# A change to a kernel

A Trainium2 kernel in raw Bass. Each change is traced through the code before it is run; then its result is given, and at the end why.

## The inputs

From the reference program:

~~~python
kernel_name = 'mk_adj_ffn_d2_adj_r2_697c00'
~~~

The reference program's inputs, by name, type and shape:

~~~text
x: float32 [2048, 256]
adj: float32 [2048, 2048]
L0_ffn_gate_w: float32 [64, 256]
L0_ffn_w1: float32 [64, 256, 128]
L0_ffn_w3: float32 [64, 256, 128]
L0_ffn_w2: float32 [64, 128, 256]
L0_ffn_sw1: float32 [256, 256]
L0_ffn_sw3: float32 [256, 256]
L0_ffn_sw2: float32 [256, 256]
L1_gnn_W_sa: float32 [256, 256]
L1_gnn_a_sa: float32 [1, 512]
L1_gnn_W_gcnb: float32 [256, 256]
L1_gnn_b_gcnb: float32 [256]
L1_gnn_Wa: float32 [1, 512]
L1_gnn_ba: float32 [1]
L1_gnn_Wb: float32 [1, 512]
L1_gnn_bb: float32 [1]
L1_ffn_Wg: float32 [256, 8]
L1_ffn_W1: float32 [8, 256, 256]
L1_ffn_b1: float32 [8, 256]
L1_ffn_W2: float32 [8, 256, 256]
L1_ffn_b2: float32 [8, 256]
L1_ffn_gamma: float32 [8, 256]
L1_ffn_beta: float32 [8, 256]
~~~

## The kernel

This version passes the check below. Parts that the changes do not touch are left out, as marked.

~~~python
from contextlib import ExitStack
import concourse.bass as bass
from concourse import mybir
P = 128
N = 2048
D = 256
NT = N // P
DC = D // P
E0, H0, CAP = 64, 128, 512
E1, H1 = 8, 256
TOPK = 2
ROUTE_SCALE = 2.5
EPS = 1e-5
PAIRS = N * TOPK
# ... lines 15 to 20 stand in the diff
ALU, ACT = mybir.AluOpType, mybir.ActivationFunctionType
X = mybir.AxisListType.X
class Chain:
    def __init__(self, eng, sem):
        self.eng, self.sem, self.base, self.n, self.per = eng, sem, 0, 0, None
    def link(self, ins):
        self.n += 1
        ins.then_inc(self.sem, 1)
        self.eng.wait_ge(self.sem, self.base + self.n)
    def enter(self, turn, per):
        self.start, self.per = self.base + self.n, per
        self.base, self.n = self.start + (turn - 1) * per, 0
    def leave(self, turns):
        assert self.n == self.per, (self.n, self.per)
        self.base, self.n, self.per = self.start + (turns - 1) * self.per, 0, None
def rolled(eng, turns, body, chain=None, per=0):
    body(0)
    with eng.Fori(1, turns) as i:
        if chain:
            chain.enter(i, per)
        body(i)
        if chain:
            chain.leave(turns)
# ... lines 44 to 49 stand in the diff
        def sb(name, shape, dt=F32):
            return ctx.enter_context(nc.sbuf_tensor(name, shape, dt))
        def sem(name):
            return ctx.enter_context(nc.semaphore(name))
# ... lines 54 to 56 left out
        TT = [T0, T1]
        table = [dram("table0", (P * T0, 1), I32), dram("table1", (P * T1, 1), I32)]
        y_dram = [dram("y0_dram", (T0 * P, D)), dram("y1_dram", (T1 * P, D))]
# ... lines 60 to 70 left out
        wm = sb("wm", [P, U, 3 * D])
        xg = sb("xg", [P, U, D])
        y_sb = sb("y_sb", [P, U, D])
# ... lines 74 to 81 left out
        gate_sb = sb("gate_sb", [P, DC, E0])
        sw13_sb = sb("sw13_sb", [P, DC, 2 * D])
        sw2_sb = sb("sw2_sb", [P, DC, D])
        wc_sb = sb("wc_sb", [P, DC, 2 * DA])
        wv_sb = sb("wv_sb", [P, DC, 2])
        wsaT_sb = sb("wsaT_sb", [P, DC, D])
        acol_sb = sb("acol_sb", [P, DC, 2])
        wab_sb = sb("wab_sb", [P, DC, 4])
        slw = sb("slw", [P, DC, P])
        bab_sb = sb("bab_sb", [P, 2])
        bgcn_sb = sb("bgcn_sb", [P, D])
        wg1_sb = sb("wg1_sb", [P, DC, E1])
        b1_sb = sb("b1_sb", [P, E1, DC])
# ... lines 95 to 128 left out
        tot = sb("tot", [P, 4, E0])
        toti = sb("toti", [P, E0], I32)
        slot = sb("slot", [P, TOPK, NT])
        slot_i = sb("slot_i", [P, TOPK, NT], I32)
        sp_i = sb("sp_i", [P, TOPK, NT], I32)
        sp_f = sb("sp_f", [P, TOPK, NT])
        sq_f = sb("sq_f", [P, TOPK, NT])
        addr = sb("addr", [P, TOPK, NT], I32)
        back = sb("back", [P, TOPK, NT], I32)
        wts = sb("wts", [P, TOPK, NT])
        ws = sb("ws", [P, 4, NT])
        et_f = sb("et_f", [P, 1])
# ... lines 141 to 152 stand in the diff
        s = {n: sem(n) for n in names}
        x_in = [sem(f"x_in{i}") for i in range(4)]
        adj4_in = [sem(f"adj4_in{i}") for i in range(4)]
        adj_in = [sem(f"adj_in{i}") for i in range(2)]
        xn_out = [sem(f"xn_out{i}") for i in range(2)]
# ... lines 158 to 164 stand in the diff
        block = ctx.enter_context(nc.Block())
        tiled = [a.rearrange("(t p) d -> t p d", p=P) for a in xn_dram]
        y_tiled = [a.rearrange("(t p) d -> t p d", p=P) for a in y_dram]
        CONSTS = 12
        @block.sync
        def _(sp):
            def load_adj(t, dst, signal):
                sp.dma_start(dst, adjb[bass.ds(t, 1), :, :].rearrange("a p n -> (a p) n")).then_inc(signal, 16)
            load_adj(0, adj4[0], adj4_in[0])
            for q in range(4):
# ... lines 175 to 180 stand in the diff
                    load_adj(4 * i + u + 4, adj4[u], adj4_in[u])
            sp.wait_ge(s["zero_in"], 1)
            for l in range(2):
                sp.dma_start(table[l].rearrange("(p t) a -> p (t a)", p=P), zero_i[:, 0:TT[l]]).then_inc(s["w_in"], 16)
            def store_rows(layer):
                with sp.Fori(0, NT // 2) as i:
                    for half in range(2):
                        sp.wait_ge(s["ln_ready"], 2 * NT * layer + 2 * i + half + 1)
                        sp.dma_start(tiled[layer][bass.ds(2 * i + half, 1), :, :].rearrange("a p n -> (a p) n"), xn_t[:, half, :]).then_inc(xn_out[half], 16)
            def routed(layer):
                sp.wait_ge(s["rt_ready"], layer + 1)
                sp.dma_start(et_row[layer][0:1, :], et_i[0:TT[layer], 0:1]).then_inc(s["et_in"], 16)
                sp.wait_ge(s["scat"], 16 * TOPK * NT * (layer + 1))
                sp.dma_start(tab[layer][:, :], table[layer].rearrange("(p t) a -> p (t a)", p=P)).then_inc(s["tabled"], 16)
# ... lines 195 to 215 stand in the diff
            with sp.Fori(0, NT // 2 - 1) as i:
                for half in range(2):
                    sp.wait_ge(s["e_ready"], 2 * i + half + 1)
                    sp.wait_ge(s["pa_done"], 2 * i + half + 1)
                    load_adj(2 * i + half + 2, adj_buf[:, half, :], adj_in[half])
            sp.wait_ge(s["pe_done"], NT)
            sp.dma_start(gam_bc, gamma.rearrange("e d -> (e d)").partition_broadcast(P).rearrange("p (e d) -> p e d", e=E1)).then_inc(s["gb_in"], 16)
            sp.dma_start(bet_bc, beta.rearrange("e d -> (e d)").partition_broadcast(P).rearrange("p (e d) -> p e d", e=E1)).then_inc(s["gb_in"], 16)
            sp.dma_start(b2_sb, b2.rearrange("(a e) d -> a e d", a=1)).then_inc(s["gb_in"], 16)
            store_rows(1)
# ... lines 226 to 232 stand in the diff
                             xs[:, bass.ds(i, 1), :].rearrange("p a d -> p (a d)")).then_inc(s["out_done"], 16)
            sp.wait_ge(s["out_done"], 16 * NT)
        @block.gpsimd
        def _(pool):
            own = Chain(pool, s["pool_ch"])
            own.link(pool.memset(ident[:, :], 0.0))
            own.link(pool.memset(tri_b[:, :], 1.0))
            own.link(pool.affine_select(out=ident[:, :], in_=ident[:, :], compare_op=ALU.not_equal, fill=1.0, base=0,
                                        pattern=[[-1, P]], channel_multiplier=1))
            own.link(pool.affine_select(out=tri_b[:, :], in_=tri_b[:, :], compare_op=ALU.is_gt, fill=0.0, base=0,
                                        pattern=[[1, P]], channel_multiplier=-1))
            own.link(pool.memset(ones_b[:, :], 1.0))
            own.link(pool.memset(ones_e[:, :], 1.0))
            own.link(pool.memset(ones_f[:, :], 1.0))
            own.link(pool.iota(iota_e[:, :], pattern=[[1, E0]], base=0, channel_multiplier=0, allow_small_or_imprecise_dtypes=True))
            own.link(pool.iota(tile_no[:, :], pattern=[[0, 1]], base=0, channel_multiplier=1, allow_small_or_imprecise_dtypes=True))
            own.link(pool.iota(tok[:, :], pattern=[[P, NT]], base=0, channel_multiplier=1))
            own.link(pool.memset(eps_sb[:, :], EPS))
# ... lines 251 to 256 stand in the diff
                pool.tensor_tensor(inc_buf[:, half, :], inc_buf[:, half, :], adj4[u], ALU.add).then_inc(s["inc_ready"], 1)
            with pool.Fori(0, NT // 4) as i:
                for u in range(4):
                    add_adj(4 * i + u, u)
            def scatter_tokens(layer):
                pool.wait_ge(s["w_in"], 32)
                pool.wait_ge(s["addr_ready"], layer + 1)
                for t in range(NT):
                    for k in range(TOPK):
# ... lines 266 to 291 stand in the diff
                        at = NT * TOPK * layer + n
                        if n >= U:
                            pool.wait_ge(back_used, at - U + 1)
# ... lines 295 to 315 stand in the diff
                act.activation(rstd[:, :], mv[:, :, 1], ACT.Sqrt, bias=eps_sb[:, 0:1]).then_inc(s["rstd_ready"], 1)
            sqrt_var(1)
            def sqrt_count(t, half, reused):
                act.wait_ge(s["count_done"], t + 1)
                if reused:
                    wait(act, s["head_ready"], t - 1)
                act.activation(nrm[:, half, :], bank[half][:, 0:P], ACT.Sqrt).then_inc(s["nrm_ready"], 1)
# ... lines 323 to 328 left out
            act.wait_ge(s["inc_ready"], NT)
# ... lines 330 to 332 left out
            def copy_T(g, t, half, full):
                act.wait_ge(s["tr_done"], g + 2)
                wait(act, s["proj_done"], g)
                src = bank[4 + half][:, 0:D].rearrange("p (c n) -> p c n", c=DC)
                if full:
                    act.activation(xT[:, :, bass.ds(t * P, P)], src, ACT.Copy)
                act.activation(xT_t[:, half, :, :], src, ACT.Copy).then_inc(s["xts_ready"], 1)
# ... lines 340 to 344 left out
            act.sem_inc(s["proj_done"], 1)
            copies_T(0, True)
            act.wait_ge(s["proj_done"], NT + 1)
            act.activation(lg[:, 0:NT // 2, :], bank[6][:, :].rearrange("p (t e) -> p t e", e=E0), ACT.Copy).then_inc(s["lg_ready"], 1)
            act.activation(lg[:, NT // 2:NT, :], bank[7][:, :].rearrange("p (t e) -> p t e", e=E0), ACT.Copy).then_inc(s["lg_ready"], 1)
# ... lines 350 to 357 left out
            def copy_x(layer, t, half, reused):
                act.wait_ge(m[layer]["tr_done"], t + 1)
                if reused:
                    act.wait_ge(m[layer]["h_done"], t - 1)
                act.activation(xT_t[:, half, :, :], bank[half][:, 0:D].rearrange("p (c n) -> p c n", c=DC), ACT.Copy).then_inc(m[layer]["x_ready"], 1)
            def tanh_z(t, half, reused):
                act.wait_ge(m[0]["h_done"], t + 1)
# ... lines 365 to 383 stand in the diff
            for t in range(NT):
                act.wait_ge(s["stats_ready"], 2 + t + 1)
                act.activation(rstd[:, t:t + 1], mv[:, t, 1:2], ACT.Sqrt, bias=eps_sb[:, 0:1]).then_inc(s["rstd_ready"], 1)
# ... lines 387 to 395 left out
            def gates(t, half):
                act.wait_ge(s["pa_done"], t + 1)
                wait(act, s["o_ready"], t)
                for k in range(2):
                    act.activation(att[:, half, k:k + 1], bank[2 + half][:, D + k:D + k + 1], ACT.Tanh, scale=0.5,
                                   bias=vab[:, bass.ds(t, 1), k]).then_inc(s["at_t"], 1)
            def tanh_o(t, half):
                act.wait_ge(s["o_ready"], t + 1)
                wait(act, s["x3_done"], t)
# ... lines 405 to 418 left out
            act.wait_ge(s["proj_done"], 3 * NT + 1)
# ... lines 420 to 422 left out
            def copy_w1(t, half, reused):
                e = act.value_load(et_row[1][0:1, bass.ds(t, 1)], min_val=0, max_val=E1 - 1)
                if reused:
                    act.wait_ge(m[1]["h_done"], t - 1)
                act.activation(w1_t[:, half, :], w1_sb[:, bass.ds(e, 1), :].rearrange("p a n -> p (a n)"), ACT.Copy).then_inc(m[1]["wt_ready"], 1)
            def relu_h(t, half, reused):
                e = act.value_load(et_row[1][0:1, bass.ds(t, 1)], min_val=0, max_val=E1 - 1)
                act.wait_ge(m[1]["h_done"], t + 1)
                if reused:
                    wait(act, m[1]["y_done"], t - 1)
                for c in range(DC):
                    act.activation(g_t[:, half, c, :], bank[2 + half][:, c * P:(c + 1) * P], ACT.Relu,
                                   bias=b1_sb[:, bass.ds(e, 1), c]).then_inc(m[1]["g_ready"], 1)
# ... lines 436 to 439 left out
            act.wait_ge(s["const_in"], 16 * CONSTS)
# ... lines 441 to 451 left out
            turns = (T1 - 2) // U
# ... lines 453 to 460 left out
        def _(dve):
            own = Chain(dve, s["dve"])
            link = own.link
            dve.sem_inc(s["tr_done"], 1)
            dve.wait_ge(s["consts"], 1)
            def normalise(dst, t):
                return dve.tensor_scalar(dst, xs[:, t, :], mv[:, t, 0:1], rstd[:, t:t + 1], ALU.subtract, ALU.mult)
            def mask_adj(t, turn, u):
                dve.wait_ge(adj4_in[u], 16 * turn + 16)
                wait(dve, s["count_done"], t - 1)
                dve.tensor_scalar(mask[:, u % 2, :], adj4[u], 0.0, None, ALU.is_gt).then_inc(s["mask_ready"], 1)
# ... lines 472 to 480 left out
            last.then_inc(s["stats_ready"], 1)
            dve.wait_ge(s["rstd_ready"], 1)
# ... lines 483 to 486 left out
            def heads(t, u, reused):
                half = u % 2
                dve.wait_ge(s["nrm_ready"], t + 1)
                if reused:
                    wait(dve, s["prod_done"], t - 1)
                link(dve.tensor_scalar(nrm[:, half, :], nrm[:, half, :], 1e-12, None, ALU.max))
                link(dve.reciprocal(nrm[:, half, :], nrm[:, half, :]))
                dve.scalar_tensor_tensor(out=inc_buf[:, half, :].rearrange("p (t i) -> p t i", i=P),
                                         in0=adj4[u].rearrange("p (t i) -> p t i", i=P), scalar=0.0,
                                         in1=nrm[:, half, :].unsqueeze(1).to_broadcast([P, NT, P]),
                                         op0=ALU.is_gt, op1=ALU.mult).then_inc(s["head_ready"], 1)
            def passed():
                dve.sem_inc(s["waits_passed"], 1)
# ... lines 500 to 505 left out
            def finish_rows(t, half):
                dve.wait_ge(s["prod_done"], t + 1)
                link(dve.reciprocal(rden[:, half:half + 1], bank[2 + half][:, D:D + 1]))
                row = xs[:, bass.ds(t, 1), :].rearrange("p a d -> p (a d)")
                dve.scalar_tensor_tensor(out=row, in0=bank[2 + half][:, 0:D], scalar=rden[:, half:half + 1], in1=row,
                                         op0=ALU.mult, op1=ALU.add).then_inc(s["x1_done"], 1)
                dve.wait_ge(s["x1_done"], t + 1)
# ... lines 513 to 529 left out
            dve.sem_inc(s["stats_ready"], 1)
            def normalise_tiles(phase, layer):
                link(dve.reciprocal(rstd[:, :], rstd[:, :]))
                def two(i):
                    for half in range(2):
                        t = 2 * i + half
                        g = NT * phase + t
                        wait(dve, s["tr_done"], g)
                        wait(dve, xn_out[half], 16 * (NT // 2) * layer + 16 * i)
                        dve.tensor_scalar(xn_t[:, half, :], xs[:, bass.ds(t, 1), :].rearrange("p a d -> p (a d)"),
                                          mv[:, bass.ds(t, 1), 0], rstd[:, bass.ds(t, 1)], ALU.subtract, ALU.mult).then_inc(s["ln_ready"], 1)
                rolled(dve, NT // 2, two)
            dve.wait_ge(s["rstd_ready"], 2)
            normalise_tiles(0, 0)
            def route(layer):
                E, T = (E0, T0) if layer == 0 else (E1, T1)
# ... lines 546 to 553 left out
                dve.sem_inc(s["sc_ready"], 1)
# ... lines 555 to 566 left out
                dve.sem_inc(s["cnt_ready"], 1)
# ... lines 568 to 582 left out
                tt = bank[5][:, 256:256 + E]
                if layer == 0:
                    link(dve.tensor_scalar(tot[:, 0, 0:E], tt, float(CAP), float(P - 1), ALU.min, ALU.add))
                else:
                    link(dve.tensor_scalar(tot[:, 0, 0:E], tt, float(P - 1), None, ALU.add))
                link(dve.tensor_copy(toti[:, 0:E], tot[:, 0, 0:E]))
                link(dve.tensor_scalar(toti[:, 0:E], toti[:, 0:E], 7, None, ALU.arith_shift_right))
                link(dve.tensor_copy(tot[:, 1, 0:E], toti[:, 0:E]))
                link(dve.tensor_tensor_scan(tot[:, 2, 0:E], ones_e[:, 0:E], tot[:, 1, 0:E], 0.0, ALU.mult, ALU.add))
                link(dve.tensor_tensor(tot[:, 3, 0:E], tot[:, 2, 0:E], tot[:, 1, 0:E], ALU.subtract))
# ... lines 593 to 598 stand in the diff
                        pos = bank[6 + b][:, :].rearrange("p (t e) -> p t e", e=E)
                        h = slice(b * NT // 2, (b + 1) * NT // 2)
                        last = dve.tensor_scalar(rt1[:, h, :], pos, float(CAP), DROPPED, ALU.is_ge, ALU.mult)
                    link(last)
                    for b in range(2):
                        pos = bank[6 + b][:, :].rearrange("p (t e) -> p t e", e=E)
# ... lines 605 to 607 left out
                else:
                    link(dve.tensor_copy(rt1[:, :, 0:E], bank[7][:, 0:NT * E].rearrange("p (t e) -> p t e", e=E)))
# ... lines 610 to 639 left out
            def gate_h(t, half, reused):
                dve.wait_ge(m[0]["th_ready"], t + 1)
                link(dve.scalar_tensor_tensor(out=av[:, half, 0:P], in0=th[:, half, 0:P], scalar=1.0, in1=bank[2 + half][:, 0:P], op0=ALU.add, op1=ALU.mult))
                if reused:
# ... lines 644 to 664 stand in the diff
            link(dve.tensor_copy(wc_sb[:, :, DA + D:2 * DA], wab_sb[:, :, 0:2]))
            link(dve.tensor_copy(wv_sb[:, :, :], wab_sb[:, :, 2:4]))
            dve.sem_inc(s["gnn_in"], 1)
            def combine(layer, t):
                for k in range(TOPK):
                    n = TOPK * t + k
                    dve.wait_ge(back_in[n % U], 16 * (n // U + 1) + 16 * (TOPK * NT // U) * layer)
                    dve.scalar_tensor_tensor(out=xs[:, t, :], in0=xg[:, n % U, :], scalar=wts[:, k, t:t + 1], in1=xs[:, t, :],
                                             op0=ALU.mult, op1=ALU.add).then_inc(back_used, 1)
                    dve.wait_ge(back_used, NT * TOPK * layer + n + 1)
            def norm_t(t):
                dve.wait_ge(s["rstd_ready"], 2 + t + 1)
                link(dve.reciprocal(rstd[:, t:t + 1], rstd[:, t:t + 1]))
                dve.wait_ge(s["tr_done"], NT + t)
                dve.wait_ge(xn_out[t % 2], 16 * (NT // 2))
                normalise(xn_t[:, t % 2, :], t).then_inc(s["ln_ready"], 1)
            def keep_proj(t):
                half = t % 2
                dve.wait_ge(s["proj_done"], 1 + NT + t + 1)
# ... lines 684 to 688 left out
            for t in range(NT):
                combine(0, t)
                link(dve.bn_stats(st6[:, t, :], xs[:, t, :]))
                dve.bn_aggr(mv[:, t, :], st6[:, t, :]).then_inc(s["stats_ready"], 1)
# ... lines 693 to 704 left out
            def attention(t, turn, half, reused):
                dve.wait_ge(s["e_exp"], t + 1)
                dve.wait_ge(adj_in[half], 16 * turn + 16)
# ... lines 708 to 749 left out
            dve.sem_inc(s["stats_ready"], 1)
            dve.wait_ge(s["rstd_ready"], 2 + NT + 1)
            normalise_tiles(2, 1)
            route(1)
            def stats_y(t, u):
                half = u % 2
                dve.wait_ge(m[1]["y_done"], t + 1)
# ... lines 757 to 759 left out
                dve.bn_aggr(mvl[:, half, :], st6l[:, half, :]).then_inc(m[1]["var_ready"], 1)
            def norm_y(t, u, turn):
                half = u % 2
# ... lines 763 to 769 stand in the diff
            dve.wait_ge(s["et_in"], 32)
            dve.wait_ge(s["gb_in"], 48)
            stats_y(0, 0)
            turns = (T1 - 2) // U
# ... lines 774 to 777 left out
            rolled(dve, turns, expert_turn1, own, 4 * U)
            for t in range(U * turns + 1, T1):
# ... lines 780 to 782 left out
            for t in range(NT):
                combine(1, t)
                dve.sem_inc(s["x3_done"], 1)
        @block.tensor
        def _(pe):
            pe.wait_ge(s["consts"], 1)
            def count(t, half, reused):
                pe.wait_ge(s["mask_ready"], t + 1)
                if reused:
                    pe.wait_ge(s["nrm_ready"], t - 1)
                for j in range(NT):
                    last = pe.matmul(bank[half][:, 0:P], ones_b[:, :], mask[:, half, j * P:(j + 1) * P], start=(j == 0), stop=(j == NT - 1))
                last.then_inc(s["count_done"], 1)
# ... lines 796 to 800 left out
            def aggregate(t, half, reused):
                if reused:
                    wait(pe, s["x1_done"], t - 1)
# ... lines 804 to 815 left out
            def transposes(g, half):
                pe.wait_ge(s["ln_ready"], g + 1)
                for c in range(DC):
                    last = pe.transpose(bank[4 + half][:, c * P:(c + 1) * P], xn_t[:, half, c * P:(c + 1) * P], ident[:, :])
                last.then_inc(s["tr_done"], 1)
            def logits(phase, t, half, w, dst):
                g = NT * phase + t
                pe.wait_ge(s["xts_ready"], g + 1)
                for c in range(DC):
                    last = pe.matmul(dst, xT_t[:, half, c, :], w[:, c, :], start=(c == 0), stop=(c == DC - 1))
                last.then_inc(s["proj_done"], 1)
            pe.wait_ge(s["const_in"], 16 * CONSTS)
# ... lines 828 to 835 left out
            def positions(layer, E, banks, total):
# ... lines 837 to 843 left out
                pe.matmul(total[:, 256:256 + E], ones_b[:, :], pre[:, NT, 0:E], start=True, stop=True).then_inc(s["pos_done"], 1)
# ... lines 845 to 856 left out
            positions(0, E0, [bank[6], bank[7]], bank[5])
            for c in range(4):
# ... lines 859 to 862 left out
                for j in range(4):
                    t = 4 * c + j
                    if t >= 2:
                        pe.wait_ge(s["sh_x"], t - 1)
                    for k in range(DC):
# ... lines 868 to 885 stand in the diff
                    for k in range(DC):
                        last = pe.matmul(bank[2 + half][:, v * P:(v + 1) * P], wm[:, u, v * D + k * P:v * D + (k + 1) * P], xT_t[:, half, k, :],
                                         start=(k == 0), stop=(k == DC - 1))
                last.then_inc(m[0]["h_done"], 1)
            def down0(t, u):
                half = u % 2
                pe.wait_ge(m[0]["g_ready"], t + 1)
# ... lines 893 to 918 stand in the diff
            last.then_inc(s["slw_ready"], 1)
            pe.wait_ge(s["gnn_in"], 1)
            pe.wait_ge(m[0]["y_ready"], T0)
            def project(t):
                half = t % 2
                g = NT + t
                pe.wait_ge(s["xts_ready"], g + 1)
                if t >= 2:
                    pe.wait_ge(s["proj_used"], t - 1)
                for k in range(DC):
                    pe.matmul(bank[half][:, 0:DA], xT_t[:, half, k, :], wc_sb[:, k, 0:DA], start=(k == 0), stop=(k == DC - 1))
# ... lines 930 to 933 left out
                last.then_inc(s["proj_done"], 1)
# ... lines 935 to 946 left out
            def attend(t, turn, half, reused):
                if reused:
                    pe.wait_ge(s["o_ready"], t - 1)
                pe.wait_ge(adj_in[half], 16 * turn + 16)
# ... lines 951 to 961 left out
            def hidden1(t, u, reused):
                half = u % 2
                pe.wait_ge(m[1]["x_ready"], t + 1)
                pe.wait_ge(m[1]["wt_ready"], t + 1)
                if reused:
                    wait(pe, m[1]["g_ready"], 2 * t - 2)
# ... lines 968 to 971 left out
                last.then_inc(m[1]["h_done"], 1)
            def down1(t, u):
                half = u % 2
                e = pe.value_load(et_row[1][0:1, bass.ds(t, 1)], min_val=0, max_val=E1 - 1)
                pe.wait_ge(m[1]["g_ready"], 2 * t + 2)
                if not isinstance(t, int) or t >= U:
                    wait(pe, m[1]["y_ready"], t - U + 1)
                for k in range(DC):
                    pe.matmul(bank[4 + u][:, 0:D], g_t[:, half, k, :], w2_sb[:, bass.ds(e, 1), k * D:(k + 1) * D].rearrange("p a d -> p (a d)"), start=(k == 0), stop=False)
                pe.matmul(bank[4 + u][:, 0:D], ones_f[0:1, :], b2_sb[0:1, bass.ds(e, 1), :].rearrange("p a d -> p (a d)"), start=False, stop=True).then_inc(m[1]["y_done"], 1)
# ... lines 982 to 1004 stand in the diff
def kernel(x, adj, L0_ffn_gate_w, L0_ffn_w1, L0_ffn_w3, L0_ffn_w2, L0_ffn_sw1, L0_ffn_sw3, L0_ffn_sw2, L1_gnn_W_sa, L1_gnn_a_sa,
           L1_gnn_W_gcnb, L1_gnn_b_gcnb, L1_gnn_Wa, L1_gnn_ba, L1_gnn_Wb, L1_gnn_bb, L1_ffn_Wg, L1_ffn_W1, L1_ffn_b1, L1_ffn_W2,
           L1_ffn_b2, L1_ffn_gamma, L1_ffn_beta):
# ... lines 1008 to 1047 left out
~~~

## The check

Each version is built for the chip and then run in the instruction-level simulator with its race detector on. The run must end, and the outputs must be finite and agree with the reference within bounds. A version can fail by a data race, a semaphore race, a deadlock, NaN or inf, wrong values, a read of memory that it has not written, or a refusal by the build. The simulator fills memory that was never written with NaN and refuses most reads of bytes that still belong to an earlier tile. The race detector takes semaphore waits and drains, with what follows from them, as order. Queue order serves between TensorE's matmuls and transposes, except in the row-tile case below; on another engine it does not order a compute instruction's write after an earlier compute instruction's read, whatever the distance. It also counts as data races, when nothing orders them, two engines on one PSUM bank and 32-partition quadrant, reads included; two matmuls from different row tiles of one tiling mode into one bank and quadrant; and two Pool instructions in which different Q7 cores both read or both write the same 16 partitions, the cores being counted from each operand's start partition. A wait on an engine's compute instruction covers its earlier compute instructions. Most reads of SBUF or PSUM bytes last written under another tensor's name are refused, padding included.

## Change 1, to the kernel above

~~~diff
--- before.py
+++ after.py
@@ -15,6 +15,7 @@
 U = 4
 T0 = -(-(PAIRS // P + E0 - 1) // U) * U
 T1 = -(-(PAIRS // P + E1 - 1) // U) * U
+MAIN = E0
 DROPPED = float(2 ** 22)
 DA = D + 2
 F32, BF16, I32, U32 = mybir.dt.float32, mybir.dt.bfloat16, mybir.dt.int32, mybir.dt.uint32
@@ -44,6 +45,13 @@
 def wait(eng, sem, value):
     if not isinstance(value, int) or value > 0:
         eng.wait_ge(sem, value)
+def if_more(eng, tiles, rest, sems):
+    n = eng.value_load(tiles, min_val=0, max_val=T0)
+    with eng.If(n > MAIN):
+        rest()
+    with eng.Else():
+        for signal, value in sems:
+            eng.sem_inc(signal, value)
 def build(nc, x, adjb, gate, sw13, sw2, moe0, wgnn, wsaT, acol, wab, bab, bgcn, wg1, w1, w2, b1, b2, gamma, beta, out):
     ctx = ExitStack()
     with ctx:
@@ -141,12 +149,13 @@
         et_i = sb("et_i", [P, 1], I32)
         et_junk = sb("et_junk", [P, E0])
         et_row = [sb("et_row0", [1, T0], I32), sb("et_row1", [1, T1], I32)]
+        tiles_i = sb("tiles_i", [1, 1], I32)
         tab = [sb("tab0", [P, T0], I32), sb("tab1", [P, T1], I32)]
         idx_t = sb("idx_t", [P, U, 1], I32)
         zero_i = sb("zero_i", [P, T0], I32)
         bank = [ctx.enter_context(nc.psum_tensor(f"bank{i}", [P, 512], F32)) for i in range(8)]
-        names = """const_in zero_in consts mask_ready count_done nrm_ready head_ready inc_ready adj_free prod_done x1_done
-            dve act_ch pool_ch stats_ready rstd_ready ln_ready tr_done xts_ready xT_ready proj_done gnn_in
+        names = """fill_ready filled const_in zero_in consts mask_ready count_done nrm_ready head_ready inc_ready adj_free prod_done x1_done
+            dve pool_ch stats_ready rstd_ready ln_ready tr_done xts_ready xT_ready proj_done gnn_in
             lg_ready cnt_ready pos_done rt_ready addr_ready scat tabled et_in sh_h sh_t sh_g sh_y sh_x
             w0_ready slw_ready slbc_done slbc_ready e_neg e_exp e_ready pa_done pe_done at_z at_t o_ready o_t x3_done
             out_done gb_in w12_in pool_passed waits_passed wcol_ready sc_ready proj_used w_in""".split()
@@ -158,7 +167,10 @@
         m = [{n: sem(f"{n}_{l}") for n in "idx_ready tr_done x_ready h_done th_ready g_ready y_done y_ready wt_ready var_ready sd_ready".split()}
              for l in range(2)]
         xg_in = [sem(f"xg_in{i}") for i in range(U)]
+        xg_more = [sem(f"xg_more{i}") for i in range(U)]
         wm_in = [sem(f"wm_in{i}") for i in range(U)]
+        wm_more = [sem(f"wm_more{i}") for i in range(U)]
+        y_more = [sem(f"y_more{i}") for i in range(U)]
         y_out = [sem(f"y_out{i}") for i in range(U)]
         back_in = [sem(f"back_in{i}") for i in range(U)]
         back_used = sem("back_used")
@@ -175,6 +187,16 @@
                 sp.dma_start(xs[:, 4 * q:4 * q + 4, :], x[4 * q * P:(4 * q + 4) * P, :].rearrange("(t p) d -> p t d", p=P)).then_inc(x_in[q], 16)
             for u in range(1, 4):
                 load_adj(u, adj4[u], adj4_in[u])
+            for dst, src in ((gate_sb[:, :, :], gate), (sw13_sb[:, :, :], sw13), (sw2_sb[:, :, :], sw2),
+                             (wc_sb[:, :, 0:D], wgnn[:, :, 0:D]), (wc_sb[:, :, DA:DA + D], wgnn[:, :, D:2 * D]),
+                             (wsaT_sb[:, :, :], wsaT), (acol_sb[:, :, :], acol), (wab_sb[:, :, :], wab),
+                             (bab_sb[:, :], bab.partition_broadcast(P)), (bgcn_sb[:, :], bgcn.partition_broadcast(P)),
+                             (wg1_sb[:, :, :], wg1), (b1_sb[:, :, :], b1),):
+                sp.dma_start(dst, src).then_inc(s["const_in"], 16)
+            sp.wait_ge(s["fill_ready"], 1)
+            with sp.Fori(MAIN // U, T0 // U) as i:
+                sp.dma_start(y_dram[0].rearrange("(i u p) d -> i p u d", u=U, p=P)[bass.ds(i, 1), :, :, :].rearrange("a p u d -> (a p) u d"),
+                             xg[:, :, :]).then_inc(s["filled"], 16)
             with sp.Fori(0, NT // 4 - 1) as i:
                 for u in range(4):
                     sp.wait_ge(s["inc_ready"], 4 * i + u + 1)
@@ -195,21 +217,28 @@
             store_rows(0)
             routed(0)
             sp.wait_ge(s["et_in"], 16)
-            def load_w(t, u):
+            def load_w(t, u, loads):
                 e = sp.value_load(et_row[0][0:1, bass.ds(t, 1)], min_val=0, max_val=E0 - 1)
-                sp.dma_start(wm[:, u, :], moe0[bass.ds(e, 1), :, :].rearrange("a p n -> (a p) n")).then_inc(wm_in[u], 16)
-            def store_y(layer, t, u):
+                sp.dma_start(wm[:, u, :], moe0[bass.ds(e, 1), :, :].rearrange("a p n -> (a p) n")).then_inc(loads[u], 16)
+            def store_y(layer, t, u, stores):
                 sp.wait_ge(m[layer]["y_ready"], t + 1)
-                sp.dma_start(y_tiled[layer][bass.ds(t, 1), :, :].rearrange("a p n -> (a p) n"), y_sb[:, u, :]).then_inc(y_out[u], 16)
-            for u in range(U):
-                load_w(u, u)
-            with sp.Fori(0, T0 // U - 1) as i:
+                sp.dma_start(y_tiled[layer][bass.ds(t, 1), :, :].rearrange("a p n -> (a p) n"), y_sb[:, u, :]).then_inc(stores[u], 16)
+            def weights_and_results(first, n, loads, stores):
                 for u in range(U):
-                    sp.wait_ge(m[0]["y_done"], U * i + u + 1)
-                    load_w(U * i + u + U, u)
-                    store_y(0, U * i + u, u)
-            for u in range(U):
-                store_y(0, T0 - U + u, u)
+                    if first:
+                        sp.wait_ge(m[0]["y_done"], first - U + u + 1)
+                    load_w(first + u, u, loads)
+                with sp.Fori(0, n // U - 1) as i:
+                    for u in range(U):
+                        sp.wait_ge(m[0]["y_done"], first + U * i + u + 1)
+                        load_w(first + U * i + u + U, u, loads)
+                        store_y(0, first + U * i + u, u, stores)
+                for u in range(U):
+                    store_y(0, first + n - U + u, u, stores)
+            weights_and_results(0, MAIN, wm_in, y_out)
+            sp.wait_ge(s["rt_ready"], 1)
+            if_more(sp, tiles_i[0:1, 0:1], lambda: weights_and_results(MAIN, T0 - MAIN, wm_more, y_more),
+                    [])
             sp.wait_ge(s["inc_ready"], NT)
             for half in range(2):
                 load_adj(half, adj_buf[:, half, :], adj_in[half])
@@ -226,7 +255,7 @@
             routed(1)
             with sp.Fori(0, T1 // U) as i:
                 for u in range(U):
-                    store_y(1, U * i + u, u)
+                    store_y(1, U * i + u, u, y_out)
             with sp.Fori(0, NT) as i:
                 sp.wait_ge(s["x3_done"], NT + i + 1)
                 sp.dma_start(out.rearrange("(t p) d -> t p d", p=P)[bass.ds(i, 1), :, :].rearrange("a p n -> (a p) n"),
@@ -251,6 +280,7 @@
             pool.memset(zero_i[:, :], 0).then_inc(s["zero_in"], 1)
             pool.wait_ge(s["zero_in"], 1)
             pool.sem_inc(s["consts"], 1)
+            pool.memset(xg[:, :, :], 0.0).then_inc(s["fill_ready"], 1)
             def add_adj(t, u):
                 half = u % 2
                 pool.wait_ge(s["head_ready"], t + 1)
@@ -266,26 +296,26 @@
                         pool.indirect_dma_start(out=table[layer], out_offset=bass.IndirectOffsetOnAxis(ap=addr[:, k, t:t + 1], axis=0),
                                                 in_=tok[:, t:t + 1], in_offset=None,
                                                 bounds_check=P * TT[layer] - 1, oob_is_err=False).then_inc(s["scat"], 16)
-            def gather_rows(layer, t, u, wait):
+            def gather_rows(layer, t, u, wait, signals=xg_in):
                 if wait:
                     pool.wait_ge(m[layer]["tr_done"], t - U + 1)
                 pool.tensor_copy(idx_t[:, u, :], tab[layer][:, bass.ds(t, 1)]).then_inc(m[layer]["idx_ready"], 1)
                 pool.wait_ge(m[layer]["idx_ready"], t + 1)
                 pool.sem_inc(s["pool_passed"], 1)
                 pool.indirect_dma_start(out=xg[:, u, :], out_offset=None, in_=xn_dram[layer],
-                                        in_offset=bass.IndirectOffsetOnAxis(ap=idx_t[:, u, 0:1], axis=0)).then_inc(xg_in[u], 16)
+                                        in_offset=bass.IndirectOffsetOnAxis(ap=idx_t[:, u, 0:1], axis=0)).then_inc(signals[u], 16)
             def gather_tiles(layer):
                 pool.wait_ge(s["tabled"], 16 * (layer + 1))
                 for half in range(2):
                     pool.wait_ge(xn_out[half], 16 * (NT // 2) * (layer + 1))
                 for u in range(U):
                     gather_rows(layer, u, u, False)
-                with pool.Fori(1, TT[layer] // U) as i:
+                with pool.Fori(1, (T1 if layer else MAIN) // U) as i:
                     for u in range(U):
                         gather_rows(layer, U * i + u, u, True)
             def gather_results(layer):
                 for u in range(U):
-                    pool.wait_ge(y_out[u], 16 * (T0 // U) + (16 * (T1 // U) if layer else 0))
+                    pool.wait_ge(y_out[u], 16 * (MAIN // U) + (16 * (T1 // U) if layer else 0))
                 n = 0
                 for t in range(NT):
                     for k in range(TOPK):
@@ -295,21 +325,24 @@
                         pool.indirect_dma_start(out=xg[:, n % U, :], out_offset=None, in_=y_dram[layer],
                                                 in_offset=bass.IndirectOffsetOnAxis(ap=back[:, k, t:t + 1], axis=0)).then_inc(back_in[n % U], 16)
                         n += 1
+            pool.wait_ge(s["filled"], 16 * (T0 - MAIN) // U)
             scatter_tokens(0)
             gather_tiles(0)
+            def gather_more():
+                with pool.Fori(MAIN // U, T0 // U) as i:
+                    for u in range(U):
+                        gather_rows(0, U * i + u, u, True, xg_more)
+                for q in y_more:
+                    pool.wait_ge(q, 16 * (T0 - MAIN) // U)
+            pool.wait_ge(s["rt_ready"], 1)
+            pool.wait_ge(m[0]["tr_done"], MAIN)
+            if_more(pool, tiles_i[0:1, 0:1], gather_more, [(m[0]["idx_ready"], T0 - MAIN), (s["pool_passed"], T0 - MAIN)])
             gather_results(0)
             scatter_tokens(1)
             gather_tiles(1)
             gather_results(1)
         @block.scalar
         def _(act):
-            own = Chain(act, s["act_ch"])
-            for dst, src in ((gate_sb[:, :, :], gate), (sw13_sb[:, :, :], sw13), (sw2_sb[:, :, :], sw2),
-                             (wc_sb[:, :, 0:D], wgnn[:, :, 0:D]), (wc_sb[:, :, DA:DA + D], wgnn[:, :, D:2 * D]),
-                             (wsaT_sb[:, :, :], wsaT), (acol_sb[:, :, :], acol), (wab_sb[:, :, :], wab),
-                             (bab_sb[:, :], bab.partition_broadcast(P)), (bgcn_sb[:, :], bgcn.partition_broadcast(P)),
-                             (wg1_sb[:, :, :], wg1), (b1_sb[:, :, :], b1),):
-                act.dma_start(dst, src).then_inc(s["const_in"], 16)
             act.wait_ge(s["consts"], 1)
             def sqrt_var(n):
                 act.wait_ge(s["stats_ready"], n)
@@ -365,19 +398,25 @@
                 if reused:
                     wait(act, m[0]["g_ready"], t - 1)
                 act.activation(th[:, half, 0:P], bank[2 + half][:, 0:P], ACT.Tanh, scale=0.5).then_inc(m[0]["th_ready"], 1)
-            copy_x(0, 0, 0, False)
-            def act_step(t, u, nxt, reused, reused_x):
-                if nxt:
-                    copy_x(0, t + 1, (u + 1) % 2, reused_x)
-                tanh_z(t, u % 2, reused)
-            act_step(0, 0, True, False, False)
-            turns = (T0 - 2) // U
-            def expert_turn(i):
-                for j in range(U):
-                    act_step(U * i + 1 + j, (1 + j) % U, True, True, True)
-            rolled(act, turns, expert_turn)
-            for t in range(U * turns + 1, T0):
-                act_step(t, t % U, t + 1 < T0, True, True)
+            def functions(first, n):
+                later = first > 0
+                copy_x(0, first, 0, later)
+                copy_x(0, first + 1, 1, later)
+                tanh_z(first, 0, later)
+                turns = (n - 2) // U
+                with act.Fori(0, turns) as i:
+                    for j in range(U):
+                        copy_x(0, first + U * i + 2 + j, j % 2, True)
+                        tanh_z(first + U * i + 1 + j, (1 + j) % 2, True)
+                for t in range(first + U * turns + 1, first + n):
+                    if t + 1 < first + n:
+                        copy_x(0, t + 1, (t + 1) % 2, True)
+                    tanh_z(t, t % 2, True)
+            functions(0, MAIN)
+            act.wait_ge(s["rt_ready"], 1)
+            act.wait_ge(m[0]["g_ready"], MAIN)
+            if_more(act, tiles_i[0:1, 0:1], lambda: functions(MAIN, T0 - MAIN),
+                    [(m[0]["x_ready"], T0 - MAIN), (m[0]["th_ready"], T0 - MAIN)])
             act.wait_ge(s["slw_ready"], 1)
             for c in range(DC):
                 act.activation(wc_sb[:, c, D:DA], bank[6][:, 2 * c:2 * c + 2], ACT.Copy, scale=-1.0).then_inc(s["wcol_ready"], 1)
@@ -593,6 +632,8 @@
                 link(dve.tensor_scalar(et_junk[:, 0:E], tot[:, 2, 0:E], tile_no[:, 0:1], None, ALU.is_le))
                 link(dve.reduce_sum(et_f[:, :], et_junk[:, 0:E], X))
                 link(dve.tensor_scalar(et_f[:, :], et_f[:, :], float(E - 1), None, ALU.min))
+                if layer == 0:
+                    link(dve.tensor_copy(tiles_i[0:1, :], tot[0:1, 2, E - 1:E]))
                 dve.tensor_copy(et_i[:, :], et_f[:, :]).then_inc(s["rt_ready"], 1)
                 if layer == 0:
                     for b in range(2):
@@ -644,21 +685,35 @@
                     wait(dve, m[0]["y_done"], t - 1)
                 dve.scalar_tensor_tensor(out=g_t[:, half, 0, :], in0=bank[2 + half][:, P:2 * P], scalar=0.5, in1=av[:, half, 0:P],
                                          op0=ALU.mult, op1=ALU.mult).then_inc(m[0]["g_ready"], 1)
-            def copy_y(t, u, turn):
+            def copy_y(stores, t, u, turn):
                 dve.wait_ge(m[0]["y_done"], t + 1)
-                wait(dve, y_out[u], 16 * turn)
+                wait(dve, stores[u], 16 * turn)
                 dve.tensor_copy(y_sb[:, u, :], bank[4 + u % 2][:, 0:D]).then_inc(m[0]["y_ready"], 1)
-            gate_h(0, 0, False)
-            turns = (T0 - 2) // U
-            def expert_turn(i):
-                for j in range(U):
-                    gate_h(U * i + 1 + j, (1 + j) % 2, True)
-                    copy_y(U * i + j, j, i)
-            rolled(dve, turns, expert_turn, own, U)
-            for t in range(U * turns + 1, T0):
-                gate_h(t, t % 2, True)
-                copy_y(t - 1, (t - 1) % U, (t - 1) // U)
-            copy_y(T0 - 1, (T0 - 1) % U, (T0 - 1) // U)
+            def gated(first, n):
+                stores = y_more if first else y_out
+                gate_h(first, 0, first > 0)
+                gate_h(first + 1, 1, first > 0)
+                copy_y(stores, first, 0, 0)
+                gate_h(first + 2, 0, True)
+                copy_y(stores, first + 1, 1, 0)
+                turns = (n - 4) // U
+                def step(t, u, turn):
+                    gate_h(t, u % 2, True)
+                    copy_y(stores, t - 1, (u - 1) % U, turn)
+                def some(i):
+                    for j in range(U):
+                        step(first + U * i + 3 + j, (3 + j) % U, i + (j >= 2))
+                rolled(dve, turns, some, own, U)
+                for t in range(first + U * turns + 3, first + n):
+                    gate_h(t, t % 2, True)
+                    copy_y(stores, t - 1, (t - 1) % U, (t - 1 - first) // U)
+                copy_y(stores, first + n - 1, (n - 1) % U, (n - 1) // U)
+            gated(0, MAIN)
+            dve.wait_ge(s["rt_ready"], 1)
+            for q in y_out:
+                dve.wait_ge(q, 16 * MAIN // U)
+            if_more(dve, tiles_i[0:1, 0:1], lambda: gated(MAIN, T0 - MAIN),
+                    [(m[0]["g_ready"], T0 - MAIN), (m[0]["y_ready"], T0 - MAIN), (s["dve"], T0 - MAIN)])
             dve.wait_ge(s["const_in"], 16 * CONSTS)
             dve.wait_ge(s["wcol_ready"], DC)
             link(dve.tensor_copy(slw[:, :, :], wc_sb[:, :, D:D + 1].to_broadcast([P, DC, P])))
@@ -763,7 +818,7 @@
                 e = dve.value_load(et_row[1][0:1, bass.ds(t, 1)], min_val=0, max_val=E1 - 1)
                 dve.wait_ge(m[1]["sd_ready"], t + 1)
                 link(dve.reciprocal(att[:, half, 1:2], att[:, half, 0:1]))
-                dve.wait_ge(y_out[u], 16 * (T0 // U) + 16 * turn)
+                dve.wait_ge(y_out[u], 16 * (MAIN // U) + 16 * turn)
                 link(dve.tensor_scalar(y_sb[:, u, :], bank[4 + u][:, 0:D], mvl[:, half, 0:1], att[:, half, 1:2], ALU.subtract, ALU.mult))
                 link(dve.tensor_tensor(y_sb[:, u, :], y_sb[:, u, :], gam_bc[:, bass.ds(e, 1), :].rearrange("p a d -> p (a d)"), ALU.mult))
                 dve.tensor_tensor(y_sb[:, u, :], y_sb[:, u, :], bet_bc[:, bass.ds(e, 1), :].rearrange("p a d -> p (a d)"), ALU.add).then_inc(m[1]["y_ready"], 1)
@@ -868,18 +923,17 @@
                         last = pe.matmul(bank[4 + j % 2][:, 0:D], sg[:, k, j * P:(j + 1) * P], sw2_sb[:, k, :], start=(k == 0), stop=(k == DC - 1))
                     last.then_inc(s["sh_y"], 1)
             pe.wait_ge(s["sh_x"], NT)
-            def tr_x(layer, t, u, turn, reused):
-                base = 16 * (T0 // U) * layer
-                pe.wait_ge(xg_in[u], base + 16 * turn + 16)
+            def tr_x(layer, loads, t, u, turn, reused):
+                pe.wait_ge(loads[u], 16 * turn + 16)
                 if reused:
                     wait(pe, m[layer]["x_ready"], t - 1)
                 for c in range(DC):
                     last = pe.transpose(bank[u % 2][:, c * P:(c + 1) * P], xg[:, u, c * P:(c + 1) * P], ident[:, :])
                 last.then_inc(m[layer]["tr_done"], 1)
-            def hidden0(t, u, turn, reused):
+            def hidden0(loads, t, u, turn, reused):
                 half = u % 2
                 pe.wait_ge(m[0]["x_ready"], t + 1)
-                pe.wait_ge(wm_in[u], 16 * turn + 16)
+                pe.wait_ge(loads[u], 16 * turn + 16)
                 if reused:
                     wait(pe, m[0]["g_ready"], t - 1)
                 for v in range(2):
@@ -893,26 +947,34 @@
                 if not isinstance(t, int) or t >= 2:
                     pe.wait_ge(m[0]["y_ready"], t - 1)
                 pe.matmul(bank[4 + half][:, 0:D], g_t[:, half, 0, :], wm[:, u, 2 * D:3 * D], start=True, stop=True).then_inc(m[0]["y_done"], 1)
-            tr_x(0, 0, 0, 0, False)
-            tr_x(0, 1, 1, 0, False)
-            hidden0(0, 0, 0, False)
-            for t in (1, 2):
-                tr_x(0, t + 1, t + 1, 0, True)
-                hidden0(t, t, 0, True)
-                down0(t - 1, t - 1)
-            turns = (T0 - 4) // U
-            with pe.Fori(0, turns) as i:
-                for j in range(U):
-                    t, u = U * i + 3 + j, (3 + j) % U
-                    tr_x(0, t + 1, (u + 1) % U, i + 1, True)
-                    hidden0(t, u, i + (1 if j else 0), True)
-                    down0(t - 1, (u - 1) % U)
-            for t in range(U * turns + 3, T0):
-                if t + 1 < T0:
-                    tr_x(0, t + 1, (t + 1) % U, (t + 1) // U, True)
-                hidden0(t, t % U, t // U, True)
-                down0(t - 1, (t - 1) % U)
-            down0(T0 - 1, (T0 - 1) % U)
+            def experts0(first, n):
+                later, b = first > 0, first // U
+                loads, weights = (xg_more, wm_more) if later else (xg_in, wm_in)
+                tr_x(0, loads, first, 0, 0, later)
+                tr_x(0, loads, first + 1, 1, 0, later)
+                hidden0(weights, first, 0, 0, later)
+                for j in (1, 2):
+                    tr_x(0, loads, first + j + 1, j + 1, 0, True)
+                    hidden0(weights, first + j, j, 0, True)
+                    down0(first + j - 1, j - 1)
+                turns = (n - 4) // U
+                with pe.Fori(0, turns) as i:
+                    for j in range(U):
+                        t, u = first + U * i + 3 + j, (3 + j) % U
+                        tr_x(0, loads, t + 1, (u + 1) % U, i + 1, True)
+                        hidden0(weights, t, u, i + (j > 0), True)
+                        down0(t - 1, (u - 1) % U)
+                for t in range(first + U * turns + 3, first + n):
+                    if t + 1 < first + n:
+                        tr_x(0, loads, t + 1, (t + 1) % U, (t + 1) // U - b, True)
+                    hidden0(weights, t, t % U, t // U - b, True)
+                    down0(t - 1, (t - 1) % U)
+                down0(first + n - 1, (first + n - 1) % U)
+            experts0(0, MAIN)
+            pe.wait_ge(s["rt_ready"], 1)
+            pe.wait_ge(m[0]["y_ready"], MAIN)
+            if_more(pe, tiles_i[0:1, 0:1], lambda: experts0(MAIN, T0 - MAIN),
+                    [(m[0][q], T0 - MAIN) for q in ("tr_done", "h_done", "y_done")])
             for c in range(DC):
                 for k in range(DC):
                     last = pe.matmul(bank[6][:, 2 * c:2 * c + 2], wsaT_sb[:, k, c * P:(c + 1) * P], acol_sb[:, k, :], start=(k == 0), stop=(k == DC - 1))
@@ -982,23 +1044,23 @@
             pe.wait_ge(s["w12_in"], 32)
             pe.wait_ge(s["gb_in"], 48)
             pe.wait_ge(s["et_in"], 32)
-            tr_x(1, 0, 0, 0, False)
-            tr_x(1, 1, 1, 0, False)
+            tr_x(1, xg_in, 0, 0, MAIN // U, False)
+            tr_x(1, xg_in, 1, 1, MAIN // U, False)
             hidden1(0, 0, False)
             for t in range(1, U + 3):
-                tr_x(1, t + 1, (t + 1) % U, (t + 1) // U, True)
+                tr_x(1, xg_in, t + 1, (t + 1) % U, (MAIN + t + 1) // U, True)
                 hidden1(t, t % U, True)
                 down1(t - 1, (t - 1) % U)
             turns = (T1 - 4) // U - 1
             with pe.Fori(0, turns) as i:
                 for j in range(U):
                     t, u = U * i + U + 3 + j, (3 + j) % U
-                    tr_x(1, t + 1, (u + 1) % U, i + 2, True)
+                    tr_x(1, xg_in, t + 1, (u + 1) % U, MAIN // U + i + 2, True)
                     hidden1(t, u, True)
                     down1(t - 1, (u - 1) % U)
             for t in range(U * turns + U + 3, T1):
                 if t + 1 < T1:
-                    tr_x(1, t + 1, (t + 1) % U, (t + 1) // U, True)
+                    tr_x(1, xg_in, t + 1, (t + 1) % U, (MAIN + t + 1) // U, True)
                 hidden1(t, t % U, True)
                 down1(t - 1, (t - 1) % U)
             down1(T1 - 1, (T1 - 1) % U)
~~~

### Trace

1. The diff in order.
- `MAIN = 64`; `if_more` (load a count, If/Else); `tiles_i`; semaphores `fill_ready`, `filled`, `xg_more`, `wm_more`, `y_more`; `act_ch` dropped.
- SP: the constants move here from ACT; a zero fill of `y_dram[0]`; `weights_and_results` for 64 tiles, then conditionally 32.
- Pool: memset of `xg`, gathers for 64 tiles, `gather_more`.
- ACT: `functions`. DVE: `tiles_i` write, `gated`. PE: `experts0`.
- Layer 1: wait bases for `xg_in` and `y_out`.

2. Constants. PAIRS = 4096, so 32+63 = 95 gives T0 = 96; 32+7 = 39 gives T1 = 40. The optional part has 32 tiles, 8 per slot. Twelve tuples are listed for SP and CONSTS = 12, so `const_in` reaches 192. Only totals are waited for. ACT's `own` is removed together with `act_ch`; no printed ACT line uses it, and some ACT lines are left out.

3. Who writes `tiles_i` before it is read? `link(dve.tensor_copy(tiles_i[0:1, :], tot[0:1, 2, E - 1:E]))` comes before the `et_i` copy that raises `rt_ready`. Each engine waits `rt_ready >= 1` before `value_load`. The scan is inclusive, so the value is the total tile count, at most 95, inside max_val 96. Only layer 0 writes it. All five engines therefore take the same branch.

4. The fill. Pool memsets `xg` and signals `fill_ready`; SP waits, then Fori(16, 24) issues 8 DMAs, and `filled` ends at 128. Pool waits 16*32//4 = 128 before its scatters, hence before any gather overwrites `xg`. Can a fill overtake a later store to tiles 64..95? That store needs `y_ready`, which needs gathers issued after Pool's `filled` wait, so it cannot. Can SP deadlock on `fill_ready`? Pool reaches the memset without SP. The destination view [128, 4, 256] matches `xg`.

5. PE for 64 tiles: tr 0, tr 1, h 0, tr 2, h 1, d 0, tr 3, h 2, d 1. The loop has 15 turns: i=0, j=0 gives tr 4 (turn 1), h 3 (slot 3, turn 0), d 2; j=1 gives h 4 with turn 1. The last trip ends at t = 62 with tr 63; the tail does h 63, d 62, then d 63. `wm_in` and `xg_in` reach 256, which matches 16 loads per slot.

6. ACT: copies 0 and 1, tanh 0, then copy 4i+2+j and tanh 4i+1+j. For 15 turns the last copy is 61 and the last tanh 60; the tail t=61..63 copies 62 and 63. Copy 2 needs `h_done` 1, which PE gives after `x_ready` 1. In the first trip tanh 1 waits `g_ready >= 0` held in a register; that holds at once, and `th` half 1 has no earlier reader. No hazard comes from it.

7. DVE: gate 0, gate 1, copy 0, gate 2, copy 1. Gate 1 needs h 1, which PE issues before d 0. Gate 2 needs `y_done` 1, from d 0. PE's d 2 needs `y_ready` 1, from copy 0; d 3 needs `y_ready` 2, from copy 1. No cycle. In the loop copy index 4i+2 and 4i+3 use turn i, and 4i+4, 4i+5 turn i+1, matching `i + (j >= 2)`. The `av` half is rewritten two tiles later, and the link of the tile between covers the earlier read.

8. Chain count. `gated` makes 3 + 4*turns + 1 links: 64 for turns 15, 32 for turns 7. The If body thus adds 32 to `s["dve"]`, and Else adds T0 - MAIN = 32, so the Python counter stays true either way.

9. Not-taken branch: can a sequencer increment satisfy a wait too early? PE waits `y_ready >= 64` first; by then tr, h and d of 63 are complete, and ACT, DVE and SP (last y_done wait 60) have passed their waits on them. Pool's `tr_done >= 64` is reached by real transposes before the extra 32. ACT waits `g_ready >= 64`, which follows every `x_ready` and `th_ready` use. DVE is the delicate one: SP's last stores wait `y_ready` up to 64, and an early +32 would release them before the copy. `for q in y_out: dve.wait_ge(q, 16 * MAIN // U)` demands 256 in each slot, so those stores are finished. PE's and ACT's own pending waits at 64 can only be met after 64 real increments, which precede the +32. SP's Else has no signals, since nobody waits on its own y_more in that case.

10. Totals afterwards: PE's `y_ready >= T0` gets 64+32. `idx_ready` and `pool_passed` get 32 from Pool's Else, as the earlier totals had.

11. Taken branch. SP's first loads wait `y_done` 61..64, so `wm` slots are free. Pool's gather 64 waits `tr_done` 61. PE tr 64 waits `xg`'s new semaphore at 16 and `x_ready` 63, tr 65 waits `x_ready` 64; h 64 waits `wm`'s new semaphore at 16 and `g_ready` 63; d 64 waits `y_ready` 63. ACT copy 64 waits `h_done` 63 and copy 65 waits 64. DVE gate 64 waits `y_done` 63. Seven turns end with tr 95; tail turn is 95//4 - 16 = 7, wait 128, the eighth load. `y_sb` slots start at turn 0 with no y_more wait, but the `y_out` wait of 256 has freed them.

12. Results. Pool waits `y_out` 256 and, inside the branch, `y_more` 16*32//4 = 128. `gather_results` then reuses `xg`: in the untaken case Pool's `tr_done >= 64` covers PE's reads; in the taken case `y_more` does. Rows of tiles 64..95 that a dropped pair may address are zeros from the fill, under the same name, so not NaN. How `back` treats drops is in lines left out, but every row has been written.

13. Layer 1. `xg_in` starts at 256: tiles 0 and 1 pass MAIN//U = 16, i.e. wait 272. Tile 4 passes (64+4)//4 = 17. The loop uses 16+i+2 for tile 4i+8+j, correct. Pool's final `y_out` wait is 256+160 = 416. `norm_y` starts from 256; are the y_more stores from `y_sb` over by then? Pool waited for them before the gathers that DVE's `combine` awaited, so yes.

14. Legality. Pool's memset is in SBUF; `sem_inc` with 32 is a sequencer operation; `value_load` on each engine reads an int32 in SBUF. `tiles_i` adds 4 bytes, so space is no issue. An empty Else on SP depends on the builder and no printed line refuses it.

15. Weighing: no fault was found. The riskiest new access is the late store out of `y_sb` against DVE's artificial `y_ready` increment, closed by the `y_out` wait before `if_more`. Residual risk lies in control flow inside the blocks and the lines left out. The forecast is a pass.

Verdict before the run: it passes the check (chance of passing: 84 in 100).

### Result

The version passed the check.

## Why change 1 passed

A near version failed with a semaphore race:

~~~text
SemaphoreRace: SP (I-549) increments semaphore 203:y_out0 from 256 to 384 and is not ordered after DVE (I-3407)'s wait for it >= 256, which can be met by SP (I-332) (incremented it to 256) and also by this update: on hardware the wait may pass after either.
~~~

From that version to this one (the hunks that bear on the fault; 8 others are left out):

~~~diff
--- before.py
+++ after.py
@@ -170,4 +170,6 @@
         xg_more = [sem(f"xg_more{i}") for i in range(U)]
         wm_in = [sem(f"wm_in{i}") for i in range(U)]
+        wm_more = [sem(f"wm_more{i}") for i in range(U)]
+        y_more = [sem(f"y_more{i}") for i in range(U)]
         y_out = [sem(f"y_out{i}") for i in range(U)]
         back_in = [sem(f"back_in{i}") for i in range(U)]
@@ -212,26 +218,26 @@
             routed(0)
             sp.wait_ge(s["et_in"], 16)
-            def load_w(t, u):
+            def load_w(t, u, loads):
                 e = sp.value_load(et_row[0][0:1, bass.ds(t, 1)], min_val=0, max_val=E0 - 1)
-                sp.dma_start(wm[:, u, :], moe0[bass.ds(e, 1), :, :].rearrange("a p n -> (a p) n")).then_inc(wm_in[u], 16)
-            def store_y(layer, t, u):
+                sp.dma_start(wm[:, u, :], moe0[bass.ds(e, 1), :, :].rearrange("a p n -> (a p) n")).then_inc(loads[u], 16)
+            def store_y(layer, t, u, stores):
                 sp.wait_ge(m[layer]["y_ready"], t + 1)
-                sp.dma_start(y_tiled[layer][bass.ds(t, 1), :, :].rearrange("a p n -> (a p) n"), y_sb[:, u, :]).then_inc(y_out[u], 16)
-            def weights_and_results(first, n):
+                sp.dma_start(y_tiled[layer][bass.ds(t, 1), :, :].rearrange("a p n -> (a p) n"), y_sb[:, u, :]).then_inc(stores[u], 16)
+            def weights_and_results(first, n, loads, stores):
                 for u in range(U):
                     if first:
                         sp.wait_ge(m[0]["y_done"], first - U + u + 1)
-                    load_w(first + u, u)
+                    load_w(first + u, u, loads)
                 with sp.Fori(0, n // U - 1) as i:
                     for u in range(U):
                         sp.wait_ge(m[0]["y_done"], first + U * i + u + 1)
-                        load_w(first + U * i + u + U, u)
-                        store_y(0, first + U * i + u, u)
+                        load_w(first + U * i + u + U, u, loads)
+                        store_y(0, first + U * i + u, u, stores)
                 for u in range(U):
-                    store_y(0, first + n - U + u, u)
-            weights_and_results(0, MAIN)
+                    store_y(0, first + n - U + u, u, stores)
+            weights_and_results(0, MAIN, wm_in, y_out)
             sp.wait_ge(s["rt_ready"], 1)
-            if_more(sp, tiles_i[0:1, 0:1], lambda: weights_and_results(MAIN, T0 - MAIN),
-                    [(q, 16 * (T0 - MAIN) // U) for q in wm_in + y_out])
+            if_more(sp, tiles_i[0:1, 0:1], lambda: weights_and_results(MAIN, T0 - MAIN, wm_more, y_more),
+                    [])
             sp.wait_ge(s["inc_ready"], NT)
             for half in range(2):
@@ -309,5 +316,5 @@
             def gather_results(layer):
                 for u in range(U):
-                    pool.wait_ge(y_out[u], 16 * (T0 // U) + (16 * (T1 // U) if layer else 0))
+                    pool.wait_ge(y_out[u], 16 * (MAIN // U) + (16 * (T1 // U) if layer else 0))
                 n = 0
                 for t in range(NT):
@@ -325,4 +333,6 @@
                     for u in range(U):
                         gather_rows(0, U * i + u, u, True, xg_more)
+                for q in y_more:
+                    pool.wait_ge(q, 16 * (T0 - MAIN) // U)
             pool.wait_ge(s["rt_ready"], 1)
             pool.wait_ge(m[0]["tr_done"], MAIN)
@@ -676,26 +686,27 @@
                 dve.scalar_tensor_tensor(out=g_t[:, half, 0, :], in0=bank[2 + half][:, P:2 * P], scalar=0.5, in1=av[:, half, 0:P],
                                          op0=ALU.mult, op1=ALU.mult).then_inc(m[0]["g_ready"], 1)
-            def copy_y(t, u, turn):
+            def copy_y(stores, t, u, turn):
                 dve.wait_ge(m[0]["y_done"], t + 1)
-                wait(dve, y_out[u], 16 * turn)
+                wait(dve, stores[u], 16 * turn)
                 dve.tensor_copy(y_sb[:, u, :], bank[4 + u % 2][:, 0:D]).then_inc(m[0]["y_ready"], 1)
             def gated(first, n):
-                turn = first // U
+                stores = y_more if first else y_out
                 gate_h(first, 0, first > 0)
                 gate_h(first + 1, 1, first > 0)
-                copy_y(first, 0, turn)
+                copy_y(stores, first, 0, 0)
                 gate_h(first + 2, 0, True)
-                copy_y(first + 1, 1, turn)
+                copy_y(stores, first + 1, 1, 0)
                 turns = (n - 4) // U
-                with dve.Fori(0, turns) as i:
-                    own.enter(i + 1, U)
+                def step(t, u, turn):
+                    gate_h(t, u % 2, True)
+                    copy_y(stores, t - 1, (u - 1) % U, turn)
+                def some(i):
                     for j in range(U):
-                        gate_h(first + U * i + 3 + j, (3 + j) % 2, True)
-                        copy_y(first + U * i + 2 + j, (2 + j) % U, turn + i + (j >= 2))
-                    own.leave(turns + 1)
+                        step(first + U * i + 3 + j, (3 + j) % U, i + (j >= 2))
+                rolled(dve, turns, some, own, U)
                 for t in range(first + U * turns + 3, first + n):
                     gate_h(t, t % 2, True)
-                    copy_y(t - 1, (t - 1) % U, (t - 1) // U)
-                copy_y(first + n - 1, (n - 1) % U, (first + n - 1) // U)
+                    copy_y(stores, t - 1, (t - 1) % U, (t - 1 - first) // U)
+                copy_y(stores, first + n - 1, (n - 1) % U, (n - 1) // U)
             gated(0, MAIN)
             dve.wait_ge(s["rt_ready"], 1)
@@ -808,5 +819,5 @@
                 dve.wait_ge(m[1]["sd_ready"], t + 1)
                 link(dve.reciprocal(att[:, half, 1:2], att[:, half, 0:1]))
-                dve.wait_ge(y_out[u], 16 * (T0 // U) + 16 * turn)
+                dve.wait_ge(y_out[u], 16 * (MAIN // U) + 16 * turn)
                 link(dve.tensor_scalar(y_sb[:, u, :], bank[4 + u][:, 0:D], mvl[:, half, 0:1], att[:, half, 1:2], ALU.subtract, ALU.mult))
                 link(dve.tensor_tensor(y_sb[:, u, :], y_sb[:, u, :], gam_bc[:, bass.ds(e, 1), :].rearrange("p a d -> p (a d)"), ALU.mult))
~~~

The riskiest place is the untaken branch, where `Else` adds bulk increments to semaphores that still have pending waits. The code keeps one pattern. Each engine with signals first waits until the real increments of those semaphores are complete: PE on `y_ready` 64, ACT on `g_ready` 64, Pool on `tr_done` 64, DVE on `y_out` 256 per slot. SP has no such wait, and its list is `[]`.

In the near version SP's `Else` added `16 * (T0 - MAIN) // U` = 128 to `wm_in + y_out`. That is the message's step from 256 to 384 on `y_out0`. The blamed wait for 256 is likely `for q in y_out: dve.wait_ge(q, 16 * MAIN // U)`. Nothing ordered the bulk increment after that wait. SP also did not wait for its last stores to land, so on a chip the +128 could satisfy the wait while a store still reads `y_sb` (not run).

The rule, from the check and the message: an increment that could meet a wait, and that the wait did not count, must be ordered after the wait or after the increments that the wait counted. Here the optional tiles count on `wm_more` and `y_more`, and later waits start from `MAIN // U`. The next `y_out` increments are layer 1 stores, which wait on DVE's `m[1]["y_ready"]`.

The trace in hindsight. The forecast was right. Step 9 decided it: it found that DVE's +32 on `y_ready` needs the `y_out` wait of 256, and that SP's `Else` has no signals. It did not say why signals from SP would be unsafe, which the near run shows. Recounted and sound: 64 and 32 links, 15 and 7 turns, `filled` 128, layer 1 starting at 272, final `y_out` 416. Step 12 leaves dropped pairs to left-out lines, and step 14 left the empty `Else` to the builder. The pass shows the build accepts it and that no bad value arose on this input. The near message, with its single +128, shows that the near run took the untaken branch. If the input is the same, the taken branch was not run.

To carry over. When a skipped branch is made up for by bulk semaphore increments, check for each semaphore that its real increments, DMA completions included, have finished before the bulk increment, or that every pending wait it could meet comes before it. Otherwise, see that the optional work counts on semaphores of its own.
